# A change to a kernel

A Trainium2 kernel in Tile. Each change is traced through the code before it is run; then its result is given, and at the end why.

## The inputs

From the reference program:

~~~python
kernel_name = 'mk_recurrent_d1_jaxref_r8_570c44'
def setup_inputs(seed: int=0):
    np.random.seed(seed)
    _w = jnp.asarray
    def _L0_attn_setup():
        import jax, jax.numpy as jnp
        import numpy as np
        BLOCK_H = 32
        BLOCK_W = 32
        N_FEAT = 512
        K_FEAT = 512
        key = jax.random.key(seed)
        k1, k2, k3 = jax.random.split(key, 3)
        data = jax.random.normal(k1, (4, 128, K_FEAT), dtype=jnp.float32)
        weight = jax.random.normal(k2, (N_FEAT, K_FEAT), dtype=jnp.float32) * 0.02
        nb, kb = (N_FEAT // BLOCK_H, K_FEAT // BLOCK_W)
        block_pattern = jax.random.randint(k3, (nb, kb), 0, 2, dtype=jnp.int32)
        mask = jnp.repeat(jnp.repeat(block_pattern, BLOCK_H, axis=0), BLOCK_W, axis=1)
        return {'data': data, 'weight': weight, 'mask': mask}
    _L0_attn_in = _L0_attn_setup()
    def _L0_ffn_setup():
        import jax, jax.numpy as jnp
        import numpy as np
        RMS_EPS = 1e-05
        key = jax.random.key(seed)
        k1, k2, k3, k4 = jax.random.split(key, 4)
        B, S, H, I = (1, 256, 512, 1792)
        x = jax.random.normal(k1, (B, S, H), dtype=jnp.float32)
        ln_w = jnp.ones((H,), dtype=jnp.float32)
        gate_w = jax.random.normal(k2, (I, H), dtype=jnp.float32) * 0.02
        up_w = jax.random.normal(k3, (I, H), dtype=jnp.float32) * 0.02
        down_w = jax.random.normal(k4, (H, I), dtype=jnp.float32) * 0.02
        return {'x': x, 'ln_w': ln_w, 'gate_w': gate_w, 'up_w': up_w, 'down_w': down_w}
    _L0_ffn_in = _L0_ffn_setup()
    _d = {'L0_attn_data': _L0_attn_in['data'], 'L0_attn_weight': _L0_attn_in['weight'], 'L0_attn_mask': _L0_attn_in['mask'], 'L0_ffn_ln_w': _L0_ffn_in['ln_w'], 'L0_ffn_gate_w': _L0_ffn_in['gate_w'], 'L0_ffn_up_w': _L0_ffn_in['up_w'], 'L0_ffn_down_w': _L0_ffn_in['down_w']}
    _x0 = _d['L0_attn_data']
    _d['L0_attn_data'] = jax.random.normal(jax.random.fold_in(jax.random.key(seed), 1), (2, 1024, 512), dtype=_x0.dtype)
    del _x0
    return _d
~~~

## The kernel

This version passes the check below. Parts that the changes do not touch are left out, as marked.

~~~python
from contextlib import ExitStack
import concourse.bass as bass
import concourse.tile as tile
from concourse import mybir
from concourse.masks import make_identity
from concourse._compat import with_exitstack
F32 = mybir.dt.float32
I32 = mybir.dt.int32
AF = mybir.ActivationFunctionType
ALU = mybir.AluOpType
AX = mybir.AxisListType
P = 128
W = 512
# ... lines 14 to 28 left out
):
    nc = tc.nc
    NT, H = x.shape
    KC = H // P
    G = gu.shape[0]
    NTT = NT // W
    TT = W // P
    assert KC == 4 and NTT == 4
    h_dram = tc.dram_tile([7, G, 2, P, W], F32, name="h_dram")
    s_dram = tc.dram_tile([KC, NTT, P, W], F32, name="s_dram")
    rms_dram = tc.dram_tile([NT], F32, name="rms_dram")
    fac_dram = tc.dram_tile([4, 2, W], F32, name="fac_dram")
    acc_dram = tc.dram_tile([G + 1, P, 4, W], F32, name="acc_dram")
    dw_dram = tc.dram_tile([4, P, G, 256], F32, name="dw_dram")
    const = ctx.enter_context(tc.tile_pool(name="const", bufs=1))
    small = ctx.enter_context(tc.tile_pool(name="small", bufs=2))
    big = ctx.enter_context(tc.tile_pool(name="big", bufs=1))
    ps = ctx.enter_context(tc.tile_pool(name="ps", bufs=1, space=bass.MemoryType.PSUM))
    HD = {1: 0, 2: 1, 3: 2, 5: 3, 6: 4, 7: 5, 4: 6}
    events = []
    EARLY = {}
    def at(pos, fn, *args):
        events.append((pos, len(events), fn, args))
    RINGS = (("B1", 7), ("B2", 7), ("B6", 7), ("B5", 7), ("B7", 7), ("B3", 7), ("B4", 7),
             ("acc", 8), ("v5", 9), ("vc", 4), ("s5", 2), ("s2", 2),
             ("a1", 6), ("free", 3), ("q", 5), ("s", 4), ("c1", 4), ("tmp", 6))
    mem = big.tile([P, sum(n for _, n in RINGS), W], F32, tag="mem", name="mem")
    ring, first_slot = {}, {}
    for tag, n in RINGS:
        first_slot[tag] = sum(m for _, m in ring.values())
        ring[tag] = [0, n]
    F = first_slot
    def slot(tag, name=None):
        i, n = ring[tag]
        ring[tag][0] += 1
        return mem[:, first_slot[tag] + i % n, :]
    def slots(i, n):
        return mem[:, i : i + n, :]
    PSB = {"X": 3, "Y": 2, "Z": 1, "V": 2}
    def bank(tag, name):
        return ps.tile([P, W], F32, tag=tag, name=name, bufs=PSB[tag])
    def add(eng, o, a, b, op=ALU.add):
        eng.tensor_tensor(o, a, b, op)
    dve, pool, act = nc.vector, nc.gpsimd, nc.scalar
    lnw_sb = const.tile([P, KC], F32, tag="lnw", name="lnw_sb")
    eps2 = const.tile([P, 1], F32, tag="eps2", name="eps2")
    stat_0 = const.tile([P, 1], F32, tag="stat_0", name="stat_0")
# ... lines 76 to 82 stand in the diff
        make_identity(nc, ident)
        nc.scalar.activation(stat_0, eps2, AF.Sqrt)
        nc.gpsimd.memset(ones, 1.0)
        nc.gpsimd.memset(blockones, 0.0)
        for b in range(P // BLK):
            nc.gpsimd.memset(blockones[b * BLK : (b + 1) * BLK, b * BLK : (b + 1) * BLK], 1.0)
    xt, raw, stat = {}, {}, {}
    agg = small.tile([P, NTT, TT, 2], F32, tag="agg", name="agg", bufs=1)
    fac = small.tile([P, NTT, 2, TT], F32, tag="fac", name="fac", bufs=1)
    rms = small.tile([P, NTT, TT], F32, tag="rms", name="rms", bufs=1)
    def load_x(t, i0=0, i1=TT):
        for i in range(i0, i1):
            xt[t, i] = mem[:, first_slot[("B6", "vc", "v5", "B4")[t]] + i, :]
            nc.sync.dma_start(xt[t, i], x[(t * TT + i) * P : (t * TT + i + 1) * P, :])
    def stats(t, i):
        st = small.tile([P, 6], F32, tag="st", name=f"st_{t}_{i}")
        nc.vector.bn_stats(st, xt[t, i])
        nc.vector.bn_aggr(agg[:, t, i, :], st)
    def factors(t, i=0, n=TT):
        scl, nb = fac[:, t, 0, i : i + n], fac[:, t, 1, i : i + n]
        for k in range(n):
            stat[t, i + k] = (scl[:, k : k + 1], nb[:, k : k + 1])
        rows = slice(i, i + n)
        def last():
            nc.vector.reciprocal(scl, scl)
            nc.vector.scalar_tensor_tensor(nb, agg[:, t, rows, 0], -1.0, scl, ALU.mult, ALU.mult)
        return [lambda: nc.scalar.activation(scl, agg[:, t, rows, 1], AF.Sqrt, bias=eps2, scale=1.0 + EPS), last]
    def normalise(t, i, eng, cols=slice(0, W)):
        scl, nb = stat[t, i]
        v = xt[t, i][:, cols]
        if eng is dve:
            nc.vector.tensor_scalar(v, v, scl, nb, ALU.mult, ALU.add)
# ... lines 115 to 117 left out
    def transpose(t, c, i, tag):
        if (t, c) not in pt:
            pt[t, c] = bank(tag, f"pt_{t}_{c}")
        nc.tensor.transpose(pt[t, c][:, i * P : (i + 1) * P], xt[t, i][:, c * P : (c + 1) * P], ident)
    def evacuate(t, c, eng):
        K, k, Hh, n = c // 2, c % 2, t // 2, t % 2
        tag = {(0, 0): "B1", (1, 0): "B2", (1, 1): "B3"}[K, Hh]
        r = slot("tmp" if (k, n) == (0, 1) else tag, f"raw_{c}_{t}")
        if eng is act:
# ... lines 127 to 130 left out
    def rms_factor():
        def first():
            nc.vector.tensor_scalar_add(rms, agg[:, :, :, 1], EPS)
            nc.vector.reciprocal(rms, rms)
            nc.vector.tensor_mul(rms, agg[:, :, :, 1], rms)
            nc.vector.tensor_scalar_add(rms, rms, EPS)
        return [first, lambda: nc.scalar.activation(rms, rms, AF.Sqrt)]
    def rms_store():
        b = bank("V", "rms_rows")
        nc.tensor.transpose(b[: NTT * TT, :P], rms.rearrange("p t i -> p (t i)"), ident)
        rows = small.tile([NTT * TT, P], F32, tag="rows", name="rms_rows")
        nc.vector.tensor_copy(rows, b[: NTT * TT, :P])
        nc.sync.dma_start(rms_dram.rearrange("(i p) -> i p", p=P), rows)
    rms_bc = {}
    def rms_rows(t):
        rms_bc[t] = mem[:, F["a1"] + t, :]
        nc.sync.dma_start(rms_bc[t], rms_dram[t * W : (t + 1) * W].unsqueeze(0).to_broadcast([P, W]))
    u12, fac_bc = {}, {}
    def load_xt(t, c):
        K, k, n = c // 2, c % 2, t % 2
        v = mem[:, F["v5"] + 4 + 2 * n + k, :] if K == 0 else slot("tmp" if (k, n) == (0, 1) else "B3")
        (u12 if K == 0 else raw)[(k, n) if K == 0 else (c, t)] = v
        nc.sync.dma_start(v, x_t[c, t])
    def fac_rows(t):
        b = bank("V", f"fac_rows_{t}")
        nc.tensor.transpose(b[: 2 * TT, :P], fac[:, t].rearrange("p f i -> p (f i)"), ident)
        rows = small.tile([2 * TT, P], F32, tag="rows", name=f"fac_sb_{t}")
        nc.scalar.copy(rows, b[: 2 * TT, :P])
        nc.sync.dma_start(fac_dram[t].rearrange("f (i p) -> (f i) p", p=P), rows)
        for f in range(2):
            fac_bc[t, f] = mem[:, (F["B6"] - 1 if t > 1 else F["B5"] + 3) + 2 * t + f, :]
            nc.sync.dma_start(fac_bc[t, f], fac_dram[t, f].unsqueeze(0).to_broadcast([P, W]))
    def scale_xt(t, c, f):
        v = u12[c, t % 2] if c < 2 else raw[c, t]
# ... lines 165 to 205 stand in the diff
        if q in (1, 2, 3):
            bblk[q, k, n] = B(*{1: (0, 0), 2: (1, 0), 3: (1, 1)}[q])
            return
        o = mem[:, F["free"], :] if (q, k, n) == (4, 0, 1) else slot("tmp" if (k, n) == (0, 1) else f"B{q}")
        a, b, op = {
            7: lambda: (B(1, 1), u12[k, n], ALU.subtract),
            6: lambda: (bblk[7, k, n], B(0, 0), ALU.add),
            5: lambda: (B(1, 1), bblk[6, k, n], ALU.subtract),
            4: lambda: (B(1, 0), bblk[6, k, n], ALU.subtract),
        }[q]()
        if (q, k, n) in held:
            a, b = {7: (a, held[q, k, n]), 6: (a, held[q, k, n]), 5: (held[q, k, n], b)}[q]
        add(eng, o, a, b, op)
        bblk[q, k, n] = o
    held = {}
    def hold(key, v):
        held[key] = bank("V", "held_" + "_".join(map(str, key)))
        nc.scalar.copy(held[key], v())
    def outer_b_held(pos, lag, q, k, n):
        v = {7: lambda: u12[k, n], 6: lambda: raw[k, n], 5: lambda: raw[2 + k, 2 + n]}[q]
        at(pos - lag, hold, (q, k, n), v)
        at(pos, outer_b, q, k, n, dve)
    def inner_b_held(pos, lag, q, m):
        at(pos - lag, hold, (q, m), lambda: bblk[q, *{5: (0, 1), 6: (1, 1)}[m]])
        at(pos, inner_b, q, m, dve)
    def inner_b(q, m, eng):
        b11, b12, b21, b22 = (bblk.get((q, k, n)) for k in (0, 1) for n in (0, 1))
        if q in (1, 2):
            b11, b21, b22 = (raw.get((2 * (q - 1) + k, n)) for k, n in ((0, 0), (1, 0), (1, 1)))
        o = slot(f"B{q}", f"t{q}_{m}")
        if q in (1, 2):
            b12 = pt[1, 2 * (q - 1)]
            if m == 6:
                b22 = pt[1, 2 * (q - 1) + 1]
        a, b = {
            5: lambda: (b12, b11),
            6: lambda: (b22, bop[q, 5]),
            7: lambda: (b22, b12),
            4: lambda: (b21, bop[q, 6]),
        }[m]()
        add(eng, o, held.get((q, m), a), b, ALU.subtract)
        bop[q, m] = o
    def operand(q, m):
        if m in (1, 2, 3):
            k, n = {1: (0, 0), 2: (1, 0), 3: (1, 1)}[m]
            if q in (1, 2, 3):
                K, Hh = {1: (0, 0), 2: (1, 0), 3: (1, 1)}[q]
                return raw[2 * K + k, 2 * Hh + n]
            return bblk[q, k, n]
        return bop[q, m]
    BLOCKS = (6, 5, 7, 3, 4)
    aq, aop, wblk = {}, {}, {}
# ... lines 258 to 264 stand in the diff
            if o is not a:
                nc.scalar.copy(o, a)
            return
        for c in range(2):
            cols, w = slice(c * 256, (c + 1) * 256), lnw_sb[:, 2 * K + c : 2 * K + c + 1]
            if eng is pool:
                nc.gpsimd.tensor_scalar(o[:, cols], a[:, cols], w, None, ALU.mult)
            else:
                nc.scalar.mul(o[:, cols], a[:, cols], w)
    def scale_a(g, K, eng=act):
        scaled(aq[g, 0, K], aq[g, 0, K], g, K, eng)
    def load_block(g):
        i, _ = w_slots(g)
        wblk[g] = [mem[:, i + k, :] for k in range(5)]
        for k, (R, K) in ((1, (1, 0)), (4, (1, 1)), (0, (0, 0)), (3, (0, 1))):
            nc.sync.dma_start(wblk[g][k], gu[g, R, K] if g < G else wm[R, K])
    def outer_a(g):
        b = wblk[g]
        v = {}
        def in_bank(k, K):
            v[k] = bank("V", f"a{k}_{g}")
            scaled(v[k], b[k], g, K)
        return [lambda: scaled(b[2], b[1], g, 0), lambda: scaled(b[4], b[4], g, 1), lambda: in_bank(1, 0),
                lambda: in_bank(0, 0), lambda: add(dve, b[1], v[1], b[4]),
                lambda: add(dve, b[2], v[0], b[2], ALU.subtract), lambda: add(dve, b[0], b[1], v[0], ALU.subtract),
                lambda: in_bank(3, 1), lambda: add(dve, b[3], v[3], b[0], ALU.subtract)]
    mrows = {}
    def load_mask(R, K):
        mrows[R, K] = mem[:, F["q"] + 2 * R + K, :].bitcast(I32)
        nc.sync.dma_start(mrows[R, K], mask[R, K])
    mask_sums = small.tile([P, 4, 16], F32, tag="mask_sums", name="mask_sums", bufs=1)
    def mask_rows(R, K):
        nc.vector.tensor_reduce(mask_sums[:, 2 * R + K, :], mrows[R, K].rearrange("p (b j) -> p b j", j=BLK), AX.X, ALU.add)
    def mask_blocks():
        pm = bank("V", "pm")
        nc.tensor.matmul(pm[:, :64], blockones, mask_sums.rearrange("p a b -> p (a b)"), start=True, stop=True)
        nc.vector.tensor_scalar(keep.rearrange("p a b -> p (a b)"), pm[:, :64], 0.0, None, ALU.is_gt)
    def mask_a(v, R, K):
        v = v.rearrange("p (b j) -> p b j", j=BLK)
        k = keep[:, 2 * R + K, :].unsqueeze(2).to_broadcast([P, 16, BLK])
        nc.gpsimd.tensor_tensor(v, v, k, ALU.mult)
# ... lines 306 to 311 stand in the diff
        a11, a21, a12, a22 = (a[:, :, k * P : (k + 1) * P] for k in range(4))
        s1, s2, s3, s4 = (s[:, :, k * P : (k + 1) * P] for k in range(4))
        for k in range(n):
            aop[g, qs[k0 + k]] = {1: a11[:, k], 2: a12[:, k], 3: s4[:, k], 4: a22[:, k],
                                  5: s1[:, k], 6: s2[:, k], 7: s3[:, k]}
        return [lambda: add(pool, s1, a21, a22), lambda: add(pool, s2, s1, a11, ALU.subtract),
                lambda: add(pool, s4, a12, s2, ALU.subtract), lambda: add(pool, s3, a11, a21, ALU.subtract)]
    def weights(g, q, m):
        if q < 3 and m in (1, 2, 4):
            return aq[g, 0, q - 1][:, {1: 0, 2: 2, 4: 3}[m] * P :][:, :P]
# ... lines 322 to 339 stand in the diff
                    add(dve, st["s1"], st["x"], prior(0))
        def snap(key, name, i):
            s = st[name] = slot(name, f"{name}_{j}")
            if prior is None:
                nc.scalar.copy(s, st[key])
            else:
                add(dve, s, st[key], prior(i))
        def total(key, name, i):
            if key == "z" and not seeded:
                name = "s1"
            if name:
                add(dve, dest(i), st[key], st[name])
            elif prior is None:
                nc.scalar.copy(dest(i), st[key])
            else:
                add(dve, dest(i), st[key], prior(i))
        at(EARLY.get((j, 0), 7 * j + 1), seed)
        for off, m, tag, first, snapshot, out in (
            (0, 1, "X", True, None, None),
            (2, 5, "Y", True, ("s5", 3), None),
            (3, 2, "Z", True, None, (None, 0)),
            (4, 6, "X", False, ("s2", 1), None),
            (6, 3, "Y", False, None, ("s2", 1)),
            (8, 7, "X", False, None, ("s5", 3)),
            (12, 4, "X", False, None, (None, 2)),
# ... lines 365 to 371 stand in the diff
            elif out:
                pos += 2.3 if prior is None and m == 2 and seeded else 1
                if m == 2:
                    pos = EARLY.get((j, "z"), pos)
                pos = EARLY.get((j, m, "out"), pos)
                at(pos, total, key, *out)
                after(out[1], pos)
    def group(g, where):
        def tiles(i):
            return lambda k: mem[:, i + k, :]
        acc, v5, c1 = tiles(F["acc"] + 4 * (g % 2)), tiles(F["v5"] + 4 * (g % 2)), tiles(F["c1"] if g % 2 else F["vc"])
        vc = tiles(F["tmp"] + 2 if g % 2 else F["vc"])
        h11 = tiles(F["a1"])
        acc_1 = acc
        if g == 0:
            acc_1 = tiles(F["B3"] + 3)
# ... lines 388 to 399 stand in the diff
            nc.scalar.activation(gate[key], t(), AF.Silu)
        hs, hpos = {}, {}
        def h_out(key, a, b, n):
            nc.vector.tensor_mul(a(), gate[key], b())
            hs[key] = a()
            q = {(0, 0): 1, (1, 0): 2, (1, 1): 3}.get(key[:2])
            if q:
                nc.sync.dma_start(h_dram[HD[q], g, n], a())
        def done(R, Hh, tiles):
            ready = {}
            def after(i, pos):
                r, n = divmod(i, 2)
                if g == G:
                    at(pos + 1, lambda: nc.sync.dma_start(s_dram[2 * R + r, 2 * Hh + n], tiles(i)))
                    return
# ... lines 415 to 421 stand in the diff
            return after
        def summed(dst, src, into, then=None, engines=(pool,) * 4):
            def after(i, pos):
                at(pos + 1.2, lambda: add(engines[i], into(i), dst(i), src(i)))
                if then:
                    then(i, pos + 3.2)
            return after
        nothing = lambda i, pos: None
        setup = {
            1: (None, acc_1, nothing),
            2: (acc_1, c1, done(0, 0, c1)),
            6: (acc, acc, nothing),
            5: (None, v5, summed(v5, acc, vc)),
            7: (acc, acc, summed(v5, acc, v5, done(1, 1, v5), (dve, dve, pool, pool) if g < G else (pool,) * 4)),
            3: (vc, vc, done(0, 1, vc)),
            4: (acc, acc, done(1, 0, acc)),
        }
        for q in setup:
            instance(where[g, q], g, q, *setup[q])
        def h_sum(q, n, tile_of, a, b):
            o = hs[q, n] = tile_of()
            add(pool, o, hs[a + (n,)], hs[b + (n,)], ALU.subtract)
# ... lines 444 to 450 stand in the diff
                nc.sync.dma_start(slots(F["a1"], 2), h_dram[HD[1], g].rearrange("n p w -> p n w"))
                hs.update({(0, 0, n): h11(n) for n in range(2)})
            at(rest + 24, again)
            pos = 0
            for n in (1, 0):
                for q, t, i, a, b in ((5, vc, n + 2, (0, 1), (0, 0)), (7, v5, n + 2, (1, 1), (0, 1)),
                                      (6, vc, n, (1, 1), (5,))):
                    pos = max(pos, hpos[0, 1, n], hpos[1, 1, n]) + 1.45
                    at(pos, h_sum, q, n, lambda t=t, i=i: t(i), a, b)
            for n in (1, 0):
                pos = max(pos, hpos[1, 0, n]) + 1.45
                at(pos, h_sum, 4, n, lambda n=n: acc(n + 2), (1, 0), (6,))
    K3 = G // 2
    assert G == 2 * K3 + 1
    dq, ds, dh, dt = {}, {}, {}, {}
    def quad_d(i):
        return slots(i, 4).rearrange("p s w -> p (s w)")[:, : G * 256].rearrange("p (f w) -> p f w", w=256)
    def load_d(q, i):
        dq[q] = quad_d(i)
        src = {1: (0, 0), 2: (0, 1), 4: (1, 1)}.get(q)
        nc.sync.dma_start(dq[q], down[src] if src else dw_dram[(6, 3, 7, 5).index(q)])
    def outer_d(f):
        a = slots(F["a1"] + 2, 2).rearrange("p s w -> p (s w)").rearrange("p (b w) -> p b w", w=256)
        o = mem[:, F["v5"] + 8, :].rearrange("p (b w) -> p b w", w=256)
        (a11, a12, a21, a22), (s3, s1) = (a[:, b] for b in range(4)), (o[:, b] for b in range(2))
        def load():
            for b in range(4):
                nc.sync.dma_start(a[:, b], down[b // 2, b % 2, :, f])
        def store():
            nc.sync.dma_start(dw_dram[0:2, :, f].rearrange("b p w -> p b w"), a[:, 0:2])
            nc.sync.dma_start(dw_dram[2:4, :, f].rearrange("b p w -> p b w"), o)
        v = {}
        def in_bank():
            v[0] = bank("V", f"down_{f}").rearrange("p (b w) -> p b w", w=256)
            nc.scalar.copy(v[0], a[:, 0::2])
        return [load, in_bank, lambda: add(dve, s3, v[0][:, 0], a21, ALU.subtract), lambda: add(dve, s1, v[0][:, 1], a22),
                lambda: add(dve, a11, s1, v[0][:, 0], ALU.subtract), lambda: add(pool, a12, a12, a11, ALU.subtract), store]
    def inner_d(q, i):
# ... lines 489 to 491 left out
        return [lambda: add(pool, s[:, 0], a21, a22), lambda: add(pool, s[:, 1], s[:, 0], a11, ALU.subtract),
                lambda: add(pool, s[:, 2], a12, s[:, 1], ALU.subtract), lambda: add(pool, s[:, 3], a11, a21, ALU.subtract)]
    def load_h(q, i, part):
        n, f0, f1 = part
        if n == 0 and f0 == 0:
            dh[q] = slots(i, 2 * G).rearrange("p (n f) w -> p n f w", n=2)
        nc.sync.dma_start(dh[q][:, n, f0:f1, :], h_dram[HD[q], f0:f1, n].rearrange("f p w -> p f w"))
    def inner_h(q, m, i):
# ... lines 500 to 503 left out
        add(dve, t, a, b, ALU.subtract)
    def first_h(q, k, i5, i7):
        st = {}
        def in_bank():
            st[0] = bank("V", f"h_{k}")
            nc.scalar.copy(st[0], dh[q][:, 1, k, :])
        def sums():
            for m, i in ((5, i5), (7, i7)):
                dt.setdefault((q, m), slots(i, K3))
            add(dve, dt[q, 5][:, k, :], st[0], dh[q][:, 0, k, :], ALU.subtract)
            add(dve, dt[q, 7][:, k, :], dh[q][:, 1, K3 + k, :], st[0], ALU.subtract)
        return in_bank, sums
    fin, at_later = {}, []
    def load_final(R, Hh, i, slot_s, slot_x):
        r, n = divmod(i, 2)
        t, m = 2 * Hh + n, 2 * R + r
        fin[m, t] = mem[:, slot_s, :], mem[:, slot_x, :]
        nc.sync.dma_start(fin[m, t][0], s_dram[m, t])
        s_tile = fin[m, t][0]
        at_later.append(lambda: nc.gpsimd.tensor_tensor(s_tile, s_tile, rms_bc[t], ALU.mult))
        nc.sync.dma_start(fin[m, t][1], x_t[m, t])
    def finish(R, Hh, i, y, pos, eng, part=slice(0, W), source=None):
# ... lines 526 to 528 left out
        def silu():
            b[0] = bank("V", f"silu_{m}_{t}")
            nc.scalar.activation(b[0][:, part], y[:, part] if source is None else source(), AF.Silu)
        def last():
            add(eng, y[:, part], y[:, part], fin[m, t][1][:, part])
            nc.sync.dma_start(out_t[m * P : (m + 1) * P, t * W : (t + 1) * W][:, part], y[:, part])
# ... lines 535 to 537 left out
    def down_instance(o, q, where_, prior, dest, after):
        st = {}
        def mm(k, key, w, b, first):
            if first and key not in st:
                st[key] = bank(key[0].upper(), f"d{key}_{q}")
            nc.tensor.matmul(st[key], w(), b(), start=first and key != "z", stop=True, skip_group_check=True)
        last_set, parts = q == DOWN[-1], (slice(0, W // 2), slice(W // 2, 3 * W // 4), slice(3 * W // 4, W))
        def last_four(products):
            four = [(lambda k=k: ds[q][4][:, k, :], lambda k=k: dt[q, 4][:, k, :]) for k in range(K3)]
            four.append((lambda: dq[q][:, G - 1, P :], lambda: dh[q][:, 0, G - 1, :]))
            for part in parts:
                for w, b in four:
                    def one(w=w, b=b, part=part):
                        nc.tensor.matmul(st[part.start][:, part], w(), b()[:, part], start=False, stop=True,
                                         skip_group_check=True)
                    products.append((one, (part.stop - part.start) / W))
        def base_of_last():
            for part, tag in zip(parts, "XXY"):
                st[part.start] = bank(tag, f"part_{part.start}")
                add(dve, st[part.start][:, part], st["x"][:, part], prior(2)[:, part])
        products = []
        for m, key in ((1, "x"), (5, "y"), (6, "x"), (2, "z"), (None, "z"), (None, "v"), (7, "x"), (3, "y"), (None, "y"),
                       (4, "x"), (None, "x")):
            if m is None:
                r, n = {"z": (0, 0), "v": (1, 1), "y": (0, 1), "x": (1, 0)}[key]
                products.append((key, lambda r=r: dq[q][:, G - 1, r * P : (r + 1) * P],
                                 lambda n=n: dh[q][:, n, G - 1, :], key == "v"))
# ... lines 565 to 574 left out
        for k, p in enumerate(products):
            if callable(p[0]):
                at(pos, p[0])
                pos += p[1]
            else:
                at(where_(k), mm, k, *p)
        def seed():
            st["z"] = bank("Z", f"dz_{q}")
            nc.scalar.copy(st["z"], st["x"])
        def snap(key, name, i):
            s = st[name] = slot(name)
            if prior is None:
                nc.scalar.copy(s, st[key])
            else:
                add(dve, s, st[key], prior(i))
        def total(key, i, name):
            if name:
                add(dve, dest(i), st[key], st[name])
            elif prior is None:
                nc.scalar.copy(dest(i), st[key])
            else:
                add(dve, dest(i), st[key], prior(i))
        at(where_(3), seed)
        at(where_(6), snap, "y", "s5", 3)
        at(where_(9), snap, "x", "s2", 1)
        at(where_(14), lambda: add(dve, st["s5"], st["v"], st["s5"]))
        for k, key, i, name in ((13, "z", 0, None), (17, "x", 3, "s5"), (21, "y", 1, "s2"), (25, "x", 2, None)):
            if last_set and k == 25:
                break
            at(where_(k), total, key, i, name)
            after(i, where_(k))
        if last_set:
            at(where_(17) + 0.1, base_of_last)
# ... lines 608 to 649 stand in the diff
    def warm(n, b):
# ... lines 651 to 688 stand in the diff
        at(pos + S, inner_b, q, m, eng)
    for q in (1, 2):
# ... lines 691 to 711 stand in the diff
                              (63.7, 0.9, 6, 1, 0), (68.4, 1.0, 5, 0, 0), (69.5, 1.3, 5, 1, 0)):
        outer_b_held(pos, lag, q, k, n)
    for k in (0, 1):
        for n in (0, 1):
            at(73, outer_b, 3, k, n, None)
    for q, p in ((6, 68), (5, 75), (4, 81), (7, 96), (3, 118)):
        for off, m in ((0, 5), (3, 6)):
            if q in (7, 3):
                at(p + off, inner_b, q, m, dve)
            else:
                inner_b_held(p + off, 0.9, q, m)
        for off, m in ((5.5, 7), (7.5, 4)):
            at(p + off, inner_b, q, m, pool)
    todo = {}
    for g in range(G + 1):
        p, rest = 7 * where[g, 1], 7 * where[g, BLOCKS[0]]
        for K in range(2):
            if g > 2:
# ... lines 730 to 742 stand in the diff
                todo[g, k] = fn
        at(rest - 20, block_sums)
        if g == G:
            for k, (R, K) in ((1, (1, 0)), (4, (1, 1)), (0, (0, 0)), (3, (0, 1))):
                at(rest - 20.5, lambda k=k, R=R, K=K: mask_a(wblk[G][k], R, K))
        for k, off in enumerate((-19.9, -19.3, -18.1, -17, -15.95, -15.94, -15.93, -15.3, -13.95)):
            at(rest + off, lambda g=g, k=k: todo[g, k]())
        plan(rest - 13, 2.5, inner_a(g, 2, 0, 5))
    for f in range(G):
        for off, fn in zip((8, 24.6, 26.05, 26.06, 26.07, 27.5, 30), outer_d(f)):
            at(7 * where[f, BLOCKS[0]] + off, fn)
    for i, (R, K) in enumerate(QUADS):
        at(15 + 1.2 * i, load_mask, R, K)
        at((70.2, 72.2, 74.6, 77.2)[i], mask_rows, R, K)
    at(79.5, mask_blocks)
    at(120, rms_store)
    for t in range(NTT):
        at(END + 13, rms_rows, t)
    for g in range(G + 1):
        group(g, where)
    taken = {p for p, _, fn, _ in events if fn.__name__ == "mm"}
    free = [p for p in range(END, END + 25 * 7 + 20) if p not in taken]
    DOWN = (1, 2, 6, 5, 7, 3, 4)
    def D(o):
        return lambda k: free[25 * o + k] if 25 * o + k < 25 * len(DOWN) else free[25 * o + k - 1] + 1
    H0, H1 = F["B1"], F["B6"]
    TS = [F["B7"] + K3 * k for k in range(5)]
    first_t = {5: F["q"] - 1, 7: F["vc"], 6: F["a1"], 4: TS[1]}
    b11, b12, b21, b22, e0, e1 = (0, 0, K3), (1, 0, K3), (0, K3, 2 * K3), (1, K3, 2 * K3), (0, G - 1, G), (1, G - 1, G)
    QD, later = (F["a1"] + 4, F["acc"], F["s"] + 5), {}
    for o, q in enumerate(DOWN):
        if o == 0:
            parts = [(p, 7 * where[min(k, 4) + 1, 6] + 11) for k, p in enumerate((b11, b12, b22, b21, e0, e1))]
        elif o == 1:
# ... lines 777 to 782 left out
        for k, m in enumerate((5, 6, 7, 4)):
            if o:
                at(D(o - 1)((3, 8, 12, 18)[k]) + 0.3, inner_h, q, m, TS[(4 * o + k + 3) % 5])
            elif m in (6, 4):
# ... lines 787 to 793 left out
        def weight_sums(q=q, i=F["q"] + 2 - 3 * (o % 2), o=o):
            for k, fn in enumerate(inner_d(q, i)):
                later[o, k] = fn
# ... lines 797 to 801 left out
    YACC, YV5, YC = F["v5"], F["v5"] + 4, F["vc"]
    yacc, yv5, yc = (lambda i, f=f: mem[:, f + i, :] for f in (YACC, YV5, YC))
    fin_slots = tuple(range(F["acc"] + 4, F["acc"] + 8)), tuple(range(F["tmp"] + 2, F["tmp"] + 6))
    for (R, Hh), pos in (((0, 0), [D(0)(16)] * 4), ((1, 1), [D(2)(8)] * 4),
                         ((0, 1), [D(4)(20), D(4)(24), D(5)(3), D(5)(7)]),
                         ((1, 0), [D(5)(18), D(5)(22), D(6)(1), D(6)(5)])):
        for i, p in zip((0, 3, 1, 2), pos):
            at(p, load_final, R, Hh, i, fin_slots[0][i], fin_slots[1][i])
            at(p + 9, lambda: at_later.pop(0)())
    def finishing(R, Hh, y, lag, eng):
        return lambda i, pos: finish(R, Hh, i, y(i), pos + lag, eng)
    def y_sum(into, lag, then=None):
        def after(i, pos):
            at(pos + 1.2, lambda: add(pool, into(i), yv5(i), yacc(i)))
# ... lines 816 to 827 left out
    for o, q in enumerate(DOWN):
        down_instance(o, q, D(o), *setup[q])
    with tc.manual_schedule():
        for _, _, fn, args in sorted(events, key=lambda e: e[:2]):
            fn(*args)
def kernel(**inputs):
# ... lines 834 to 839 left out
    B, S, H = x.shape
    KC = H // P
    G = a("L0_ffn_gate_w").shape[0] // P // 2
    def quads(m):
        return m.reshape(2, 2, P, 2, 2, P).transpose(0, 3, 5, 4, 1, 2).reshape(2, 2, P, 4 * P)
    def gate_up(m):
        return m.reshape(2, G, P, 2, 2, P).transpose(1, 0, 3, 5, 4, 2)[:, :, :, :, :, None, :]
    gu = np.concatenate([gate_up(a("L0_ffn_gate_w")), gate_up(a("L0_ffn_up_w"))], axis=5)
    down = a("L0_ffn_down_w").reshape(2, 2, P, 2, G, P)
    laid = {
        "x": x.reshape(B * S, H),
        "x_t": x.reshape(-1, W, KC, P).transpose(2, 0, 3, 1),
        "ln_w": a("L0_ffn_ln_w").reshape(KC, P).T,
        "gu": gu.reshape(G, 2, 2, P, 4 * P),
        "wm": quads(a("L0_attn_weight")),
        "mask": quads(a("L0_attn_mask")),
        "down": down.transpose(0, 3, 5, 4, 1, 2).reshape(2, 2, P, G, 2 * P),
# ... lines 857 to 859 left out
    for name, m in laid.items():
# ... lines 861 to 865 left out
    args.append(nc.dram_tensor("out_0", (H, B * S), F32, kind="ExternalOutput").ap())
# ... lines 867 to 869 left out
    return r.results[0]["out_0"].T.reshape(B, S, H)
~~~

## The check

Each version is built for the chip and then run in the instruction-level simulator with its race detector on. The run must end, and the outputs must be finite and agree with the reference within bounds. A version can fail by a data race, a semaphore race, a deadlock, NaN or inf, wrong values, a read of memory that it has not written, or a refusal by the build. The simulator fills memory that was never written with NaN and refuses most reads of bytes that still belong to an earlier tile. Tile gives a tile its slot at its first write; tiles of one tag take their slots in the order in which the code first writes them, while other ready work may be reordered; a deadlock over slots is found when the kernel is built.

## Change 1, to the kernel above

~~~diff
--- before.py
+++ after.py
@@ -76,7 +76,7 @@
     ident = const.tile([P, P], F32, tag="ident", name="ident")
     blockones = const.tile([P, P], F32, tag="blockones", name="blockones")
     ones = const.tile([P, 1], F32, tag="ones", name="ones")
-    rowsum = const.tile([P, 2, 2], F32, tag="rowsum", name="rowsum")
+    rowsum = const.tile([P, 2], F32, tag="rowsum", name="rowsum")
     keep = const.tile([P, 4, 16], F32, tag="keep", name="keep")
     def constants():
         nc.gpsimd.memset(eps2, EPS * EPS)
@@ -165,41 +165,33 @@
         add(pool, v, v, fac_bc[t, f], (ALU.mult, ALU.add)[f])
     rx, rop, rheld = {}, {}, {}
     def load_rx(c, t):
-        i = {0: F["B5"] + 3, 1: F["B5"] + 5, 2: F["B5"], 3: F["B7"]}[c] + t
-        rx[c, t] = mem[:, i, :]
+        rx[c, t] = mem[:, (F["B5"], F["B5"] + 1, F["B5"] + 2, F["B7"])[2 * c + t], :]
         nc.sync.dma_start(rx[c, t], x_t[c, t])
-        if (c % 2, t) != (0, 1):
-            rop[c // 2 + 1, {(0, 0): 1, (1, 0): 2, (1, 1): 3}[c % 2, t]] = rx[c, t]
+        if (c, t) != (0, 1):
+            rop[{(0, 0): 1, (1, 0): 2, (1, 1): 3}[c, t]] = rx[c, t]
     def rhold(c):
         rheld[c] = bank("V", f"rx_{c}")
         nc.scalar.copy(rheld[c], rx[c, 1])
-    def raw_b(q, m, eng):
-        c = 2 * (q - 1)
-        i = ("t5", "t6", "t7", "t4").index(f"t{m}") + 4 * (q - 1)
-        o = rop[q, m] = mem[:, (F["B5"] + 2, *range(F["B7"] + 2, F["B7"] + 7), F["free"], F["free"] + 1)[i], :]
-        if eng is dve:
-            a, b = (rheld[c], rx[c, 0]) if m == 5 else (rheld[c + 1], rop[q, 5])
-        else:
-            a, b = (rx[c + 1, 1], rx[c, 1]) if m == 7 else (rx[c + 1, 0], rop[q, 6])
+    def raw_b(m, eng):
+        o = rop[m] = mem[:, F["B7"] + m - 3 if m > 4 else F["B7"] + 1, :]
+        a, b = {5: lambda: (rheld[0], rx[0, 0]), 6: lambda: (rheld[1], rop[5]), 7: lambda: (rx[1, 1], rx[0, 1]),
+                4: lambda: (rx[1, 0], rop[6])}[m]()
         add(eng, o, a, b, ALU.subtract)
-    def row_sums(K):
-        b = bank("V", f"row_sums_{K}")
+    def row_sums():
+        b = bank("V", "row_sums")
         for r in range(2):
             for c in range(2):
-                nc.tensor.matmul(b[:, r : r + 1], aq[0, 0, K][:, (2 * c + r) * P :][:, :P], ones, start=c == 0, stop=c == 1,
+                nc.tensor.matmul(b[:, r : r + 1], aq[0, 0, 0][:, (2 * c + r) * P :][:, :P], ones, start=c == 0, stop=c == 1,
                                  skip_group_check=True)
-        if K == 0:
-            nc.vector.tensor_copy(rowsum[:, 0, :], b[:, 0:2])
-        else:
-            nc.vector.tensor_tensor(rowsum[:, 1, :], b[:, 0:2], rowsum[:, 0, :], ALU.add)
+        nc.vector.tensor_copy(rowsum, b[:, 0:2])
     fac_held = {}
     def hold_fac(n):
         fac_held[n] = bank("V", f"fac_{n}")
         nc.scalar.copy(fac_held[n], fac_bc[n, 1])
     def mend_scale(v, n):
         add(pool, v, v, fac_bc[n, 0], ALU.mult)
-    def mend_shift(v, k, r, n):
-        nc.vector.scalar_tensor_tensor(v, fac_held[n], rowsum[:, k, r : r + 1], v, ALU.mult, ALU.add)
+    def mend_shift(v, r, n):
+        nc.vector.scalar_tensor_tensor(v, fac_held[n], rowsum[:, r : r + 1], v, ALU.mult, ALU.add)
     bblk, bop = {}, {}
     def outer_b(q, k, n, eng):
         B = lambda K, H_: raw[2 * K + k, 2 * H_ + n]
@@ -258,7 +250,7 @@
     def w_slots(g):
         return (F["s"], F["s"] + 5) if g % 2 else (F["q"], F["a1"] + 4)
     def load_a(g, K):
-        aq[g, 0, K] = mem[:, F["a1"] + 2 * (g % 3) + K, :]
+        aq[g, 0, K] = mem[:, F["B7"] + 6 if (g, K) == (0, 1) else F["a1"] + 2 * (g % 3) + K, :]
         nc.sync.dma_start(aq[g, 0, K], gu[g, 0, K] if g < G else wm[0, K])
     def scaled(o, a, g, K, eng=act):
         if g == G:
@@ -306,6 +298,8 @@
     def inner_a(g, part, k0=0, n=2):
         if part == 1:
             i, si, qs = F["a1"] + 2 * (g % 3), F["s"] + 2 * (g % 2), (1, 2)
+            if (g, k0) == (0, 1):
+                i, si = F["B7"] + 5, F["B7"] + 4
         else:
             i, si, qs = *w_slots(g), BLOCKS
         a, s = slots(i + k0, n), slots(si + k0, n)
@@ -322,18 +316,18 @@
         return aop[g, q][m]
     def instance(j, g, q, prior, dest, after):
         st = {}
-        seeded = j > 3
+        seeded = j > 2
         def mm(m, tag, key, first):
             if first and key not in st:
-                st[key] = bank("Y" if key == "z" and j in (1, 3) else tag, f"{key}_{j}")
-            nc.tensor.matmul(st[key], weights(g, q, m), rop[q, m] if j < 2 else operand(q, m), start=first and not (key == "z" and seeded),
+                st[key] = bank("Y" if key == "z" and j == 2 else tag, f"{key}_{j}")
+            nc.tensor.matmul(st[key], weights(g, q, m), rop[m] if j == 0 else operand(q, m), start=first and not (key == "z" and seeded),
                              stop=True, skip_group_check=True)
         def seed():
             if seeded:
                 st["z"] = bank("Z", f"z_{j}")
                 nc.scalar.copy(st["z"], st["x"])
             else:
-                st["s1"] = slot("s2" if j % 2 else "s5", f"s1_{j}")
+                st["s1"] = slot("s2" if j == 2 else "s5", f"s1_{j}")
                 if prior is None:
                     nc.scalar.copy(st["s1"], st["x"])
                 else:
@@ -365,7 +359,7 @@
         ):
             key, pos = tag.lower(), 7 * j + off
             at(EARLY.get((j, m), pos), mm, m, tag, key, first)
-            if j < 2:
+            if j < 1:
                 pos = EARLY[j, m]
             if snapshot:
                 at(EARLY.get((j, m, "out"), pos + 1), snap, key, *snapshot)
@@ -388,12 +382,9 @@
             c1 = lambda i: mem[:, F["free"] + 2 if i == 3 else F["B4"] + 4 + i, :]
             for n in range(2):
                 for r in range(2):
-                    at(23.6 + 1.2 * (2 * n + r), lambda n=n, r=r: mend_scale(c1(2 * r + n), n))
-                    at(29 + 0.5 * (2 * n + r), lambda n=n, r=r: mend_scale(acc_1(2 * r + n), n))
-                    at((36.5, 41)[n] + 1.8 * r, lambda n=n, r=r: mend_shift(c1(2 * r + n), 1, r, n))
-                    at((46.1, 50.2)[n] + (2, 2.4)[n] * r, lambda n=n, r=r: mend_shift(acc_1(2 * r + n), 0, r, n))
-                at((35.5, 40)[n], hold_fac, n)
-                at((45, 49.2)[n], hold_fac, n)
+                    at(20.2 + 1.5 * (2 * n + r), lambda n=n, r=r: mend_scale(acc_1(2 * r + n), n))
+                    at((28, 31)[n] + 1.5 * r, lambda n=n, r=r: mend_shift(acc_1(2 * r + n), r, n))
+                at((27, 30.2)[n], hold_fac, n)
         gate = {}
         def silu(key, t):
             gate[key] = bank("V", f"gate_{g}_{key[2]}")
@@ -415,7 +406,7 @@
                 ready[i] = pos
                 if n in ready and n + 2 in ready:
                     key = (R, Hh, n)
-                    p = max(ready[n] + 1.2, ready[n + 2] - 0.5, SILU if g else (39.5, 43.8)[n])
+                    p = max(ready[n] + 1.2, ready[n + 2] - 0.5, SILU)
                     at(p, silu, key, lambda: tiles(n))
                     hpos[key] = max(p, ready[n + 2]) + (3.9 if key == (1, 1, 0) else 1.3)
                     at(hpos[key], h_out, key, lambda: tiles(n), lambda: tiles(n + 2), n)
@@ -444,7 +435,7 @@
             nc.sync.dma_start(h_dram[HD[q], g, n], o)
         sums, rest = slots(F["acc"] + 4 * (g % 2), 4), 7 * where[g, BLOCKS[0]]
         stored = sums if g else slots(F["B3"] + 3, 4)
-        at(7 * where[g, 1] + 15 if g else 55, lambda: nc.sync.dma_start(acc_dram[g], stored))
+        at(7 * where[g, 1] + 15 if g else 53, lambda: nc.sync.dma_start(acc_dram[g], stored))
         at(rest - (14 if g else 6), lambda: nc.sync.dma_start(sums, acc_dram[g]))
         if g < G:
             def again():
@@ -608,42 +599,35 @@
             for part, pos in zip(parts, (where_(23), where_(24), where_(25))):
                 finish(1, 0, 2, yacc(2), pos, dve, part, lambda part=part: st[part.start][:, part])
     QUADS = ((0, 0), (1, 0), (0, 1), (1, 1))
-    order = [(g, q) for g in range(G + 1) for q in (1, 2)]
+    order = [(0, 1), (1, 1), (1, 2), (2, 1), (2, 2), (0, 2)] + [(g, q) for g in range(3, G + 1) for q in (1, 2)]
     order += [(g, q) for g in range(G + 1) for q in BLOCKS]
     where = {gq: j for j, gq in enumerate(order)}
     N = len(order)
     END = 7 * N
     T = lambda us: (us - 14.0) / 0.86
-    S = 14
-    for j, todo in enumerate((
-        {1: 4.9, 2: 5.8, 5: 6.7, 6: 7.6, 3: 8.5, 7: 9.4, 4: 11.1, 0: 6.6, (5, "out"): 7.7, (6, "out"): 8.5, (2, "out"): 9.3,
-         (3, "out"): 10.0, (7, "out"): 10.5, (4, "out"): 12.0},
-        {1: 10.2, 2: 12.0, 5: 12.9, 6: 13.8, 3: 14.7, 7: 15.6, 4: 18.0, 0: 11.1, (5, "out"): 13.6, (6, "out"): 14.7,
-         (2, "out"): 20.4, (3, "out"): 20.3, (7, "out"): 16.4, (4, "out"): 18.9})):
-        for m, us in todo.items():
-            EARLY[(j, *m) if isinstance(m, tuple) else (j, m)] = T(us)
-    EARLY.update({(2, 1): T(10.4) + S, (2, 2): T(11.3) + S, (3, 1): T(12.1) + S, (3, 2): T(13.0) + S, (2, 0): T(11.5) + S,
-                  (3, 0): 4.3 + S, (2, "z"): 2.2 + S, (3, "z"): 4.5 + S})
-    SILU = 26.2
+    S = 7
+    for m, us in {1: 4.9, 2: 5.8, 5: 6.7, 6: 7.6, 3: 8.5, 7: 9.4, 4: 11.1, 0: 6.6, (5, "out"): 7.7, (6, "out"): 8.5,
+                  (2, "out"): 13.6, (3, "out"): 18.4, (7, "out"): 10.5, (4, "out"): 14.2}.items():
+        EARLY[(0, *m) if isinstance(m, tuple) else (0, m)] = T(us)
+    EARLY.update({(1, 1): T(10.4) + S, (1, 2): T(11.3) + S, (2, 1): T(12.1) + S, (2, 2): T(13.0) + S, (1, 0): T(11.5) + S,
+                  (2, 0): 4.3 + S, (1, "z"): 2.2 + S, (2, "z"): 4.5 + S})
+    SILU = 28.6
     at(T(-10), constants)
     at(T(-10), lambda: nc.scalar.dma_start(lnw_sb, ln_w))
     at(T(-10), load_a, 0, 0)
     for c, t in ((0, 0), (1, 0), (0, 1), (1, 1)):
         at(T(-10), load_rx, c, t)
     at(T(-10), lambda: nc.gpsimd.tensor_copy(mem[:, F["B6"], 0:1], aq[0, 0, 0][:, 0:1]))
-    at(T(-10), load_x, 0, 0, 2)
-    at(T(-10), load_a, 0, 1)
-    at(T(-10), load_rx, 2, 0)
-    at(T(-10), load_x, 0, 2, 4)
-    for c, t in ((3, 0), (2, 1), (3, 1)):
-        at(T(-10), load_rx, c, t)
+    at(T(-10), load_x, 0)
+    at(T(-10), load_x, 1, 0, 2)
     at(T(-10), load_a, 1, 0)
-    at(T(-10), load_x, 1)
+    at(T(-10), load_x, 1, 2, 4)
     at(T(-10), load_a, 1, 1)
-    at(T(8.0), load_x, 3)
     for K in range(2):
         at(T(8.0), load_a, 2, K)
+    at(T(8.0), load_x, 3)
     at(T(8.0), load_x, 2)
+    at(T(8.0), load_a, 0, 1)
     def plan(pos, step, todo):
         for i, fn in enumerate(todo):
             at(pos + step * i, fn)
@@ -651,38 +635,36 @@
         for _ in range(n):
             nc.tensor.matmul(b[:, :P], ident, ident, start=True, stop=True, skip_group_check=True)
     at(T(1.4), lambda: warm(8, bank("V", "idle")))
-    for us, fn in zip((9.3, 12.7), factors(0, 0, 2)):
+    for us, fn in zip((9.6, 10.1), factors(0, 0, 2)):
         at(T(us), fn)
-    for us, fn in zip((15.0, 15.6), factors(0, 2, 2)):
+    for us, fn in zip((11.0, 12.2), factors(0, 2, 2)):
         at(T(us), fn)
-    for t, p, step in ((1, T(19.7), 0), (3, 23.9, 0.6), (2, 36.3, 1.2)):
+    for t, p, step in ((1, T(17.6), 0), (3, 28.0, 0.1), (2, 38.5, 1.2)):
         plan(p, step, factors(t))
-    for us, i, h in ((12.8, 0, 0), (12.85, 0, 1), (12.9, 1, 0), (12.95, 1, 1), (15.7, 2, 0), (15.75, 3, 0), (15.8, 2, 1), (15.85, 3, 1)):
-        at(T(us), normalise, 0, i, act, slice(h * W // 2, (h + 1) * W // 2))
+    for us, i, h in ((10.6, 0, 0), (10.7, 1, 0), (11.1, 0, 1), (12.3, 2, 0), (12.4, 1, 1), (12.5, 2, 1), (12.6, 3, 0), (12.7, 3, 1)):
+        at(T(us), normalise, 0, i, dve if i == 3 else act, slice(h * W // 2, (h + 1) * W // 2))
     for i in range(TT):
         half = act if i < 2 else dve
-        at(T((7.6, 8.4, 13.3, 14.9)[i]), stats, 0, i)
-        at(T((17.1, 17.4, 18.2, 19.0)[i]), stats, 1, i)
+        at(T((7.6, 8.4, 9.6, 10.4)[i]), stats, 0, i)
+        at(T(14.0 + 0.82 * i), stats, 1, i)
         for h, cols in enumerate((slice(0, W // 2), slice(W // 2, W))):
             at(T(13.45 + 0.9 * h + 0.4 * (i % 2)) + S, normalise, 1, i, half, cols)
         for c in range(KC):
-            at(T(16.6 if c < 2 else 18.05) + 0.1 * c + 0.01 * i, transpose, 0, c, (0, 1, 3, 2)[i], "VVXV"[c])
+            at(T(13.0) + 0.1 * c + 0.01 * i, transpose, 0, c, (0, 1, 3, 2)[i], "VVXX"[c])
             at((T(14.35), T(14.8), T(15.25), 4.1)[c] + 0.06 * i + S, transpose, 1, c, (2, 3, 0, 1)[i], "XVVV"[c])
     at(T(3.6), scale_a, 0, 0)
-    at(T(9.1), scale_a, 0, 1)
-    at(T(14.0), scale_a, 1, 0, pool)
-    at(T(17.0), scale_a, 1, 1, pool)
-    for us, c in ((5.6, 0), (6.3, 1), (11.0, 2), (11.5, 3)):
+    at(T(12.0), scale_a, 1, 0, pool)
+    at(T(15.0), scale_a, 1, 1, pool)
+    at(24.4, scale_a, 0, 1)
+    for us, c in ((5.6, 0), (6.3, 1)):
         at(T(us), rhold, c)
-    for us, q, m, eng in ((6.1, 1, 5, dve), (6.8, 1, 6, dve), (7.0, 1, 7, pool), (8.9, 1, 4, pool), (11.9, 2, 5, dve),
-                          (12.5, 2, 6, dve), (13.3, 2, 7, pool), (15.1, 2, 4, pool)):
-        at(T(us), raw_b, q, m, eng)
-    at(T(4.8), row_sums, 0)
-    at(T(10.1), row_sums, 1)
-    at(5.4, fac_rows, 0)
-    at(16.5, fac_rows, 1)
+    for us, m, eng in ((6.1, 5, dve), (6.8, 6, dve), (7.0, 7, pool), (8.9, 4, pool)):
+        at(T(us), raw_b, m, eng)
+    at(T(4.8), row_sums)
+    at(6.6, fac_rows, 0)
+    at(9.5, fac_rows, 1)
     for c in range(KC):
-        at(T(17.2) + 0.1 * c if c < 2 else 5.1 + 0.12 * (c - 2), evacuate, 0, c, act)
+        at(T(14.4) + 0.1 * c, evacuate, 0, c, act)
         at((5.6, 2.09, 6.0, 5.05)[c] + S, evacuate, 1, c, act)
     for pos, q, m, eng in ((1.1, 1, 5, dve), (1.87, 1, 6, dve), (2.56, 1, 7, dve), (3.95, 2, 5, dve), (2.7, 1, 4, pool),
                            (5.06, 2, 6, dve), (10.05, 2, 7, dve), (5.07, 2, 4, pool)):
@@ -691,21 +673,23 @@
         for k in (0, 1):
             for n in (0, 1):
                 at(8 + S, outer_b, q, k, n, None)
+    at(5.1 + S, scale_a, 2, 0)
+    at(5.2 + S, scale_a, 2, 1)
     for i in range(TT):
-        at(17.5 + 1.7 * i, stats, 3, i)
-        at(23.5 + 2.8 * i, stats, 2, i)
+        at(20 + 2.3 * i, stats, 3, i)
+        at(29.5 + 2.6 * i, stats, 2, i)
     plan(111.5, 1.2, rms_factor())
     for k, (t, c) in enumerate((t, c) for t in (3, 2) for c in (0, 2, 1, 3)):
         at(21.0 + 1.5 * k, load_xt, t, c)
-    at(28.6, fac_rows, 3)
+    at(32.5, fac_rows, 3)
     at(44.6, fac_rows, 2)
-    for n, p0 in ((1, 33), (0, 51)):
+    for n, p0 in ((1, 34.5), (0, 51)):
         t = 2 + n
         for off, c, f in ((0, 0, 0), (1.5, 2, 0), (3, 1, 0), (4.5, 3, 0), (9 if n else 11.8, 2, 1), (10.5 if n else 13, 3, 1)):
             at(p0 + off, scale_xt, t, c, f)
     for k in (0, 1):
-        at(38.5 + 1.5 * k, outer_b, 7, k, 1, pool)
-        at(44.5 + 1.5 * k, outer_b, 6, k, 1, pool)
+        at(40 + 1.5 * k, outer_b, 7, k, 1, pool)
+        at(46.5 + 1.5 * k, outer_b, 6, k, 1, pool)
         at(61 + k, outer_b, 4, k, 1, pool)
         at(67 + 1.3 * k, outer_b, 4, k, 0, pool)
     for pos, lag, q, k, n in ((53.3, 0.9, 5, 0, 1), (55.2, 0.9, 5, 1, 1), (59.5, 0.9, 7, 0, 0), (60.8, 0.9, 6, 0, 0), (62.6, 0.9, 7, 1, 0),
@@ -730,13 +714,13 @@
                 at(p - 22, load_a, g, K)
             if g == G:
                 at(p - (10.4, 7.3)[K], lambda K=K: mask_a(aq[G, 0, K], 0, K))
-            elif g > 1:
+            elif g > 2:
                 at(p - (10.4, 7.3)[K], scale_a, g, K)
         if g > 1:
             plan(p - 7, 1, inner_a(g, 1))
         else:
-            plan(T((4.6, 16.9)[g]), 0, inner_a(g, 1, 0, 1))
-            plan((T(10.2), 16.75)[g], 0, inner_a(g, 1, 1, 1))
+            plan(T((4.6, 14.9)[g]), 0, inner_a(g, 1, 0, 1))
+            plan((27, 2.75 + S)[g], 0, inner_a(g, 1, 1, 1))
         at(rest - 29, load_block, g)
         def block_sums(g=g):
             for k, fn in enumerate(outer_a(g)):
~~~

### Trace

1. The diff, hunk by hunk.
   - `rowsum` shrinks to [P,2].
   - `load_rx`, `raw_b` and `row_sums` keep K=0 only, with new slots in B5 and B7.
   - `mend_shift` loses its `k`.
   - `load_a(0,1)` moves to B7+6. `inner_a` for (0,1) moves to B7+5+1 and B7+4+1.
   - `seeded` is now j>2. The "z" bank goes to Y for j=2 only, and `rop` serves j=0 only.
   - Group 0 mends only `acc_1`, at new positions, and its silu uses `SILU`.
   - The acc store moves to 53.
   - `order`, `EARLY`, `S`, `SILU`, the loads, stats, factors, transposes, evacuations and `fac_rows` are retimed.
   - `scale_a(2,*)` is issued explicitly.

2. Slot bases from RINGS: B1 0, B2 7, B6 14, B5 21, B7 28, B3 35, B4 42, acc 49, v5 57, vc 66, s5 70, s2 72, a1 74, free 80, q 83, s 88, c1 92, tmp 96.
   - `load_rx` index 2c+t gives slots 21, 22, 23 and 28.
   - `raw_b` gives m=4→29, 5→30, 6→31, 7→32.
   - `aq[0,0,1]` is 34. `inner_a(0,1,1,1)` forms `slots(33+1,1)`=34 and `slots(32+1,1)`=33.
   - `fac_bc` for t=0 is 24, 25 and for t=1 is 26, 27.
   - These are disjoint, and every `aop` index agrees with `aq`.

3. Does anything overwrite 33 or 34 before instance (0,2), j=5, which ends at 47? The B7 ring hands out 28 first (`outer_b` 7,1,1 at 41.5), then 29 and 30 near 60, and reaches the inner sums at 96. `load_a(3,·)` at 20 takes 74 and 75, whose g=0 reader is j=0. This closes.

4. Is every operand of j=0 written first? T(us)=(us-14)/0.86.
   - `scale_a(0,0)` is at T(3.6) and m=1 at T(4.9).
   - `inner_a` at T(4.6) covers m=5, 6, 7 and 3.
   - `raw_b` 5 at T(6.1) precedes m=5 at T(6.7), 6 at 6.8 precedes 7.6, 7 at 7.0 precedes 9.4, and 4 at 8.9 precedes 11.1.
   - The seed reads x at 6.6, before m=6 at 7.6. Snapshot y at 7.7 precedes m=3 at 8.5. Snapshot x at 8.5 precedes m=7 at 9.4. Total x at 10.5 precedes m=4 at 11.1. The sums are right.

5. Snapshot rings.
   - s5: j0 s1→70, j0 s5→71, j1 s1→70 at 4.09 (old read at -0.47), j1 s5→71 at 10, j2 s5→70 at 17.
   - s2: j0→72 (read at 5.1), j2 s1→73 at 11.3, j1→72 at 12 (read at 14), j2→73 at 19 (s1 read at 11.5).
   - No live value is replaced.

6. PSUM tags Z, Y and X.
   - Z has one buffer: j0 z ends -0.47, j1 z runs 3.86 to 9.2, j3 is seeded at 22.
   - Y has two: j0 y until 5.1, j2 z 5.84 to 11.5, j1 y 9 to 14, j2 y from 16.
   - X has three: j0 x ends 0.23, `pt_0_2` and `pt_0_3` are evacuated by 0.77. Then come j1 x at 2.81, j2 x at 4.79 and `pt_1_0` at 7.4, freed at 12.6. j3 takes one at 21.
   - Nothing exceeds its count.

7. Seeded j=3 runs its z matmul with `start=False` on data that ScalarE wrote. The Trainium skill's PSUM page says such data is added to only where `has_written` is set. The single Z bank was fully written by the z matmuls of j0 and j1, so the bits are set and the seed counts.

8. Early V bank. `pt_0_0` and `pt_0_1` run from about -1.16 to 0.57, and `fac_rows(0)` is at 6.6. `pt_1_1` runs 7.93 to 9.09, and `pt_1_2` runs 8.45 to 17.05 because of `inner_b` 2,7. `fac_rows(1)` at 9.5 takes the bank of `pt_1_1`, and `pt_1_3` at 11.1 follows it. Two suffice.

9. Later V bank. `hold_fac(0)` is written at 27 and read at 28 and 29.5. For group 1, c1 is ready at 11.5, 21, 27 and 23, so both silus clamp to 28.6, with `h_out` at 29.9. Three V tiles would be live with two buffers. Does that lock?
   - The second gate waits on ScalarE for the `mend_shift` at 29.5 on VectorE.
   - That `mend_shift` needs `fac_held[0]` (27), `rowsum`, and `acc_1` scaled by GpSimd at 21.7.
   - VectorE work between 28.6 and 29.5 in the printed lines is stats(2,0), fed by a DMA.
   - The j=4 seed on ScalarE at 29 feeds nothing VectorE does before 29.5, and `h_out` comes after it.
   - So ScalarE stalls briefly and no cycle is found, provided engines advance independently. If the manual order were one global list, this would be a deadlock. Elsewhere the V spans checked stay at two, which keeps some doubt.

10. After that, `hold_fac(1)` at 30.2 follows both gate releases and is read at 31 and 32.5. `fac_rows(3)` at 32.5 makes two. Group 2 gates are at 36.5 and 40.5, group 0 gates at 43.5 and 47.5, and `fac_rows(2)` at 44.6 fits between.

11. Is the mended `acc_1` complete before it is a prior? It is written at -0.47 (0), 5.1 (1), 0.23 (2) and -4.1 (3), scaled 20.2 to 24.7, and shifted 28 to 32.5. The first prior read is the j=5 seed path at 36. The reads end at 48, and the store to `acc_dram[0]` is at 53. Slots 38 to 41 are not reached by the B3 ring, which uses 35 to 37 until 118.
    - The x of q=2 is normalised for t=0 and 1, so c1 needs no mending.

12. Normalised x. stats(0,·) are at T 7.6, 8.4, 9.6 and 10.4. Factors complete at 10.1 and 12.2, normalise runs 10.6 to 12.7, and transposes start at 13.0. For t=1, factors come at 4.19, normalise runs 6.36 to 7.87 and transposes start at 7.4. At 7.4 they read only the first half, finished at 6.83. c=1 follows at 7.93 and c=2 at 8.45. This closes.

13. Weights. `scale_a(1,0)` at T(12) precedes `inner_a` at 1.05 and m=1 at 2.81. `scale_a(1,1)` at 1.16 precedes j2 m=1 at 4.79. `scale_a(2,·)` at 12.1 and 12.2 precedes `inner_a` at 14, and the loop skips g=2, so nothing is scaled twice. For (0,1) the scale at 24.4 precedes `inner_a` at 27 and j5 at 35.

14. Weighing. Values, slots and the X, Y and Z tags close. The riskiest new access is the second group 1 gate at 28.6, closed by the `mend_shift` at 29.5, which depends on nothing ScalarE issues later. The forecast is a pass, with a slot deadlock at build as the main alternative.

Verdict before the run: it passes the check (chance of passing: 62 in 100).

### Result

The version passed the check.

## Why change 1 passed

A near version deadlocked:

~~~text
DeadlockException: Deadlock detected!
Tile fac_rows_0_281 (needed by I-282, InstMatmult from kernel.py::156) is waiting for a slot of tag 'V' of pool 'ps' (bufs=2); all of that tag's slots are held by pt_1_1_271, pt_1_2_277.
If the tiles on a line above must be live at the same time, raise bufs= for their tag or give some of them another tag.
  line 851, in kernel: with tile.TileContext(nc) as tc:
~~~

From that version to this one:

~~~diff
--- before.py
+++ after.py
@@ -662,6 +662,6 @@
         at(T(us), raw_b, m, eng)
     at(T(4.8), row_sums)
-    at(8.6, fac_rows, 0)
-    at(9.6, fac_rows, 1)
+    at(6.6, fac_rows, 0)
+    at(9.5, fac_rows, 1)
     for c in range(KC):
         at(T(14.4) + 0.1 * c, evacuate, 0, c, act)
~~~

The easiest place to break is tag `"V"`, which has two banks (`PSB`), around `pt_1_1` and `pt_1_2`. With `S = 7`, `pt_1_1` is first written at 7.93 and last read by `evacuate` at 9.09. `pt_1_2` is first written at 8.45 and last read by `inner_b` 2,7 at 17.05. Between 8.45 and 9.09 both banks are taken.

The near version put `at(8.6, fac_rows, 0)` inside that window. Its message names `fac_rows_0` waiting, with both slots held by `pt_1_1` and `pt_1_2`. The likely cycle follows from the code. `fac_rows` also issues `nc.scalar.copy(rows, b[: 2 * TT, :P])` on ScalarE, ahead of the ScalarE evacuation of `pt_1_1` at 9.09. The copy needs the transpose, the transpose needs a slot, and the slot needs the evacuation behind the copy.

Here `at(6.6, fac_rows, 0)` runs before `pt_1_1` exists, after `pt_0_0` and `pt_0_1` are evacuated at 0.47 and 0.57. `at(9.5, fac_rows, 1)` comes after 9.09 and ends before `pt_1_3` at 11.1.

The deciding rule, from the code and the message: a tile's first write needs a free slot, and that slot's last reader must not sit behind the waiter, or behind work that needs the waiter, in an engine's fixed order.

On a chip. No chip run of this version is shown, and a pass in the simulator leaves that open.

The trace in hindsight. The forecast was right. Step 8 decided it: it placed `fac_rows(0)` at 6.6 and `fac_rows(1)` at 9.5 against the spans of `pt_1_1` and `pt_1_2`, and found two banks enough.

Step 11 is false in "The first prior read is the j=5 seed path at 36". With `seeded = j > 2`, that seed only copies `st["x"]`. The first prior read is the s5 snapshot of `prior(3)` at 7*5 + 2 + 1 = 38, still after the last shift at 32.5.

The pass settles step 9's doubt: the second group 1 gate, waiting for the `mend_shift` at 29.5, makes no deadlock. Step 9 left open how builder order works, and called the pass conditional on engines advancing independently.

To carry over. When a change retimes a short user of a two-bank PSUM tag, list the live spans of the other tiles of that tag at its new position, and check that no last reader needed to free a bank is queued behind the newcomer's own reader on the same engine.
